# A change to a kernel

A Trainium2 kernel in raw Bass. Each change is traced through the code before it is run; then its result is given, and at the end why.

## The inputs

From the reference program:

~~~python
kernel_name = 'mk_conv_seq_d4_conv_nchw512_r2_e73aa4'
~~~

The reference program's inputs, by name, type and shape:

~~~text
x: float32 [4, 256, 32, 32]
L0_conv_Wq: float32 [32, 256]
L0_conv_bq: float32 [32]
L0_conv_Wk: float32 [32, 256]
L0_conv_bk: float32 [32]
L0_conv_Wv: float32 [256, 256]
L0_conv_bv: float32 [256]
L0_conv_gamma: float32 []
L0_conv_bn_w: float32 [256]
L0_conv_bn_b: float32 [256]
L1_conv_gamma: float32 [256]
L1_conv_beta: float32 [256]
L1_conv_qkv_w: float32 [768, 256]
L1_conv_qkv_b: float32 [768]
L1_conv_proj_w: float32 [256, 256]
L1_conv_proj_b: float32 [256]
L2_conv_gn_w: float32 [256]
L2_conv_gn_b: float32 [256]
L2_conv_qkv_w: float32 [768, 256]
L2_conv_qkv_b: float32 [768]
L2_conv_proj_w: float32 [256, 256]
L2_conv_proj_b: float32 [256]
L3_conv_norm_scale: float32 [256]
L3_conv_norm_bias: float32 [256]
L3_conv_qkv_w: float32 [768, 256]
L3_conv_qkv_b: float32 [768]
L3_conv_proj_w: float32 [256, 256]
L3_conv_proj_b: float32 [256]
~~~

## The kernel

This version passes the check below. Parts that the changes do not touch are left out, as marked.

~~~python
from contextlib import ExitStack
import concourse.bass as bass
from concourse import mybir
ALU = mybir.AluOpType
ACT = mybir.ActivationFunctionType
AX = mybir.AxisListType
F32 = mybir.dt.float32
F32R = mybir.dt.float32r
BF16 = mybir.dt.bfloat16
B, C, N = 4, 256, 1024
PART = 128
CT = C // PART
NT = N // PART
HALF = N // 2
HEADS, CH = 8, 32
QUADH = 4
GROUPS = HEADS // QUADH
K0 = C // 8
STACK = 3 * CH
EPS = 1e-5
# ... lines 21 to 29 left out
NPAR = PC["bv0"] + 2
def attention_stack(nc, x, w0, w1, w2, w3, wp1, wp2, wp3, par_d, ident_d, gmat_d, out):
    with ExitStack() as ctx:
        def sb(name, shape, dt=F32, scope=ctx):
            return scope.enter_context(nc.sbuf_tensor(name, shape, dt))
# ... lines 35 to 40 stand in the diff
        ones = sb("ones", [PART, PART])
        VAR = sb("VAR", [PART, CT])
        RSTD = sb("RSTD", [PART, CT])
        MH = sb("MH", [PART, B * CT])
        MV = sb("MV", [PART, CT, 2])
        TMP = sb("TMP", [PART, CT])
        BNS = sb("BNS", [PART, CT, B * 2, 6])
        psD = ctx.enter_context(nc.psum_tensor("psD", [PART, 2, N], F32))
        psA = ctx.enter_context(nc.psum_tensor("psA", [PART, 2, HALF], F32))
        psO = ctx.enter_context(nc.psum_tensor("psO", [PART, 2, HALF], F32))
        def par(name, n=1, p=PART):
            return PAR[0:p, PC[name]:PC[name] + n]
        x_v = x.rearrange("b (t p) n -> p b t n", p=PART)
        out_v = out.rearrange("b (t p) n -> p b t n", p=PART)
        w_dram = [w.rearrange("(t p) n -> p t n", p=PART) for w in (w0, w1, w2, w3)]
        wp_dram = [None] + [w.rearrange("(t p) n -> p t n", p=PART) for w in (wp1, wp2, wp3)]
# ... lines 57 to 62 stand in the diff
                last = e.matmul(out_ap, w, m, start=(i == 0), stop=(i == len(terms) - 1))
            return last
# ... lines 65 to 74 stand in the diff
                QH = sb("QH", [PART, 2, N], F32R, stage)
                QL = sb("QL", [PART, 2, N], F32R, stage)
                VH = sb("VH", [PART, NT, C], F32R, stage)
                VL = sb("VL", [PART, NT, C], F32R, stage)
                PR = sb("P", [PART, 2, N], F32, stage)
                PTH = sb("PTH", [PART, 2, NT, HALF], F32R, stage)
# ... lines 81 to 88 stand in the diff
                SS = sb("SS", [PART, 4], F32, stage)
                RS = sb("RS", [PART, 4], F32, stage)
                GBV = sb("GBV", [PART, CT], F32, stage)
                BNF = sb("BNF", [PART, CT, 2], F32, stage)
# ... lines 93 to 96 left out
                SCB = sb("SCB", [PART, CT, B, 2], F32, stage)
                psT = psA[:, :, :].rearrange("p a n -> p (a n)")
                def raw(layer):
                    wide = 2 * K0 + C if layer == 0 else 3 * C
                    return XN[:, 0:CT * wide].rearrange("p (t n) -> p t n", t=CT)
# ... lines 102 to 107 left out
                def one_head(layer):
# ... lines 109 to 111 left out
                    NQK = 4 if L1 else 1
                    n = f"_{layer}"
                    unit_full = sem("unit_full" + n)
                    unit_low, exp_done = sem("unit_low_taken" + n), sem("exp_done" + n)
# ... lines 116 to 119 left out
                    xn_done, xh_done, xl_done = sem("xn_done" + n), sem("xh_done" + n), sem("xl_done" + n)
                    bn_done = sem("batch_normed" + n)
                    stacked, shifted = sem("stacked" + n), sem("x_shifted" + n)
                    order = [("k", i, 0) for i in range(NQK)] + [("s", 0, 0), ("s", 1, 0)]
                    for b in range(B):
                        for i in range(NT):
# ... lines 126 to 129 left out
                            if i == 6 and b + 1 < B:
                                order += [("k", k, b + 1) for k in range(2, NQK)] + [("s", 0, b + 1)]
                            if i == 7 and b + 1 < B:
                                order.append(("s", 1, b + 1))
                            if i == 3:
                                order += [("v", 0, b), ("v", 1, b)]
# ... lines 136 to 141 stand in the diff
                    for u in order:
                        if u[0] == "s":
                            exps[u] = len(exps) + 1
                        else:
                            lows[u] = len(lows) + 1
                    highs = {u: k + 1 for k, u in enumerate(u for u in order if u[0] in "kv")}
                    def k_terms(i):
                        return (KH, KL, QH, QL)[i // 2 * 2][:, i % 2, :], (KH, KL, QH, QL)[i // 2 * 2 + 1][:, i % 2, :]
                    with nc.Block() as block:
                        @block.tensor
                        def _(e):
                            def slot_taken(u):
                                k = index[u]
                                if k >= 2:
                                    old = order[k - 2]
                                    if old[0] == "s":
                                        e.wait_ge(exp_done, exps[old])
                                    else:
                                        e.wait_ge(unit_low, lows[old])
                                return k % 2
                            def project(i, b):
# ... lines 163 to 166 left out
                                slot = slot_taken(("k", i, b))
# ... lines 168 to 186 left out
                            def scores(i, b):
# ... lines 188 to 194 left out
                                for h in range(2):
# ... lines 196 to 201 left out
                                    mm = split_products(e, psD[:, slot, mv], terms)
                                mm.then_inc(unit_full, 1)
                            def transposes(i, b):
# ... lines 205 to 207 left out
                                for s in range(NT):
                                    mm = e.transpose(psT[:, s * PART:(s + 1) * PART],
                                                     PR[:, i % 2, s * PART:(s + 1) * PART], ident[:, :])
                                mm.then_inc(t_full, 1)
                            def weigh(b, h, part):
                                t, first = part // 2, part % 2 * (NT // 2)
                                if part == 0:
                                    e.wait_ge(t_low, NT * b + 4 * h + 4)
                                    if h == 0:
                                        e.wait_ge(unit_low, lows["v", 1, b])
                                if first == 0:
                                    wait(e, av_free, CT * (2 * b + h - 1) + t + 1)
                                for s in range(first, first + NT // 2):
                                    cols = slice(t * PART, (t + 1) * PART)
                                    for k, (vv, pp) in enumerate(((VH, PTH), (VH, PTL), (VL, PTH))):
                                        mm = e.matmul(psO[:, t, :], vv[:, s, cols], pp[:, h, s, :],
# ... lines 224 to 229 stand in the diff
                                if b == h == 0:
                                    e.wait_ge(wp_low, 1)
                                for o in range(CT):
                                    cols = slice(o * PART, (o + 1) * PART)
                                    mm = split_products(e, psD[:, slot, o * HALF:(o + 1) * HALF],
                                                        [(ww[:, t, cols], aa[:, t, :])
                                                         for ww, aa in ((WPH, AH), (WPL, AH), (WPH, AL)) for t in range(CT)])
                                mm.then_inc(unit_full, 1)
# ... lines 238 to 247 left out
                            for b in range(B):
                                more = b + 1 < B
                                for i in range(NT):
# ... lines 251 to 266 left out
                                        values(0, b)
                                        values(1, b)
                                    if i >= 6 and more:
# ... lines 270 to 275 stand in the diff
                                project_out(0, B - 1)
                            weigh(B - 1, 1, 2)
                            weigh(B - 1, 1, 3)
                            if L1:
                                project_out(1, B - 1)
                        @block.vector
                        def _(e):
                            def low(i, b):
# ... lines 284 to 287 left out
                                bias = par("bqk1", 4)[:, i:i + 1] if L1 else par("bqk0", 1, p)
# ... lines 289 to 314 left out
                            def attended(b, h, c):
                                mv = slice(h * HALF, (h + 1) * HALF)
                                if L1:
                                    e.wait_ge(a_high, CT * (2 * b + h) + c + 1)
                                    e.scalar_tensor_tensor(out=AL[:, c, :], in0=psO[:, c, :], scalar=par("bv1", 2)[:, c:c + 1],
                                                           in1=AH[:, c, :].bitcast(F32), op0=ALU.add,
                                                           op1=ALU.subtract).then_inc(av_free, 1)
# ... lines 322 to 324 left out
                                e.scalar_tensor_tensor(out=X[:, b, c, mv], in0=psO[:, c, :], scalar=par("gamma0"),
                                                       in1=X[:, b, c, mv], op0=ALU.mult, op1=ALU.add).then_inc(av_free, 1)
                                e.drain()
                                e.bn_stats(BNS[:, c, 2 * b + h, :], X[:, b, c, mv])
# ... lines 329 to 334 stand in the diff
                                mv = slice(h * HALF, (h + 1) * HALF)
                                for o in range(CT):
                                    last = e.scalar_tensor_tensor(out=X[:, b, o, mv], in0=psD[:, index[u] % 2, o * HALF:(o + 1) * HALF],
                                                                  scalar=par("bp1", 2)[:, o:o + 1], in1=X[:, b, o, mv],
                                                                  op0=ALU.add, op1=ALU.add)
                                last.then_inc(unit_low, 1)
                            def input_low(b):
                                for t in range(CT):
                                    e.wait_ge(xh_done, CT * b + t + 1)
                                    if L1:
                                        e.wait_ge(xn_done, CT * b + t + 1)
                                    src = XN[:, t * N:(t + 1) * N] if L1 else X[:, b, t, :]
                                    e.tensor_tensor(XL[:, t, :], src, XH[:, t, :].bitcast(F32), ALU.subtract).then_inc(xl_done, 1)
# ... lines 348 to 416 left out
                            for b in range(B):
                                more = b + 1 < B
                                for i in range(NT):
# ... lines 420 to 431 left out
                                    transposed_low(i, b)
                                    if i == 3:
                                        values_low(0, b)
# ... lines 435 to 440 stand in the diff
                                        for k in range(min(2, NQK)):
                                            low(k, b + 1)
                                    if more and i == 6:
                                        for k in range(2, NQK):
                                            low(k, b + 1)
                                    if more and i >= 6:
# ... lines 447 to 456 left out
                        def _(e):
                            def input_high(b):
                                for t in range(CT):
                                    if b and t == 0:
                                        e.wait_ge(unit_full, index["v", 1, b - 1] + 1)
                                    if L1:
                                        e.wait_ge(bn_done, CT * b + t + 1)
                                        e.activation(XH[:, t, :], X[:, b, t, :], ACT.Identity, scale=SCB[:, t, b, 0:1],
                                                     bias=SCB[:, t, b, 1:2]).then_inc(xh_done, 1)
# ... lines 466 to 471 stand in the diff
                                p = PART if L1 else 2 * K0
                                if not L1:
                                    wait(e, stacked, 16 * STACK_DMAS * b)
                                hi = k_terms(i)[0] if L1 else KL[0:p, 0, :]
                                bias = par("bqk1", 4)[:, i:i + 1] if L1 else par("bqk0", 1, p)
                                e.activation(hi, psD[0:p, index[u] % 2, :], ACT.Identity, bias=bias).then_inc(unit_high, 1)
                            def values_high(i, b):
                                u = ("v", i, b)
                                e.wait_ge(unit_full, index[u] + 1)
# ... lines 481 to 508 left out
                            for b in range(B):
                                more = b + 1 < B
                                for i in range(NT):
# ... lines 512 to 526 left out
                                    if more and i == 6:
                                        for k in range(2, NQK):
                                            high(k, b + 1)
                                    if more and i >= 6:
# ... lines 531 to 536 stand in the diff
                        def _(e):
                            def input_low(b):
                                for t in range(CT):
                                    e.wait_ge(xh_done, CT * b + t + 1)
                                    e.wait_ge(xn_done, CT * b + t + 1)
                                    e.tensor_tensor(XL[:, t, :], XN[:, t * N:(t + 1) * N], XH[:, t, :].bitcast(F32),
                                                    ALU.subtract).then_inc(xl_done, 1)
                            def shift(b):
                                for t in range(CT):
                                    e.wait_ge(xl_done, CT * b + t + 1)
                                    e.tensor_scalar(X[:, b, t, :], X[:, b, t, :], 1.0, GBV[:, t:t + 1],
                                                    ALU.mult, ALU.add).then_inc(shifted, 1)
                            def norm(i, b):
                                g = NT * b + i
# ... lines 551 to 556 stand in the diff
                                    e.wait_ge(unit_full, index["v", 1, B - 1] + 1)
                                    e.tensor_scalar(raw(1)[:, :, C:2 * C], raw(1)[:, :, C:2 * C], C ** -0.5, 1.0,
                                                    ALU.mult, ALU.mult).then_inc(w_high[1], 1)
                                    e.wait_ge(w_high[1], 1)
                                    e.tensor_copy(WH[:, :, :], raw(1)).then_inc(w_high[1], 1)
                                elif part == 1:
                                    e.wait_ge(w_high[1], 2)
                                    e.tensor_tensor(WL[:, :, :], raw(1), WH[:, :, :].bitcast(F32), ALU.subtract).then_inc(w_low[1], 1)
                                else:
                                    e.wait_ge(wp_loaded[1], 16)
# ... lines 567 to 579 left out
                            for b in range(B):
                                more = b + 1 < B
                                for i in range(NT):
                                    if i < 7:
                                        norm(i + 1, b)
                                    elif more:
                                        norm(0, b + 1)
                                    if L1 and more and i == 4:
                                        input_low(b + 1)
                                    if not L1 and more and i == 5:
# ... lines 590 to 598 stand in the diff
                            for tile, d in ((PAR, par_d), (ident, ident_d), (gmat, gmat_d)):
                                e.dma_start(tile[:, :], d).then_inc(s_const, 16)
                            for b in range(1, B):
                                e.dma_start(X[:, b], x_v[:, b]).then_inc(x_loaded[b], 16)
                            e.wait_ge(w_low[0], 1)
                            e.dma_start(raw(1), w_dram[1]).then_inc(w_loaded[1], 16)
                            e.dma_start(raw_wp1, wp_dram[1]).then_inc(wp_loaded[1], 16)
                            for b in range(B):
                                e.wait_ge(unit_low, lows["k", 0, b])
                                if b >= 2:
                                    e.wait_ge(unit_full, index["s", NT - 1, b - 2] + 1)
                                for dst, src in stack_copies(b % 2):
                                    e.dma_start(dst, src).then_inc(stacked, 16)
                            e.wait_ge(stacked, 16 * STACK_DMAS * B)
# ... lines 613 to 624 left out
        XN_AT = 12
        HALVES_AT = {"v": (0, 1), "w": (3.5, 5), "K": (28, 29.3), "Q": (30.6, 31.9), "p": (14.5, 17.5, 20.5, 23.5),
                     "z": (34.9, 2.9)}
        BANKS = 4
        SCORE_BANKS = 3
# ... lines 630 to 636 stand in the diff
                del halves["p"]
            units = [(u, at, i) for u, ats in halves.items() for i, at in enumerate(ats)]
            if first:
                units = [x for x in units if x[0] != "z" or g == 1 and x[2] == 0]
            n = QUADH * NT * 2
# ... lines 642 to 657 left out
        UNITS = [side_units(0, True), side_units(1, True), side_units(0, False), side_units(1, False),
# ... lines 659 to 692 left out
                two_phases(r, three, three, r - B, (r + 2) % B)
            phase(NGRP - 1, 1, None, None, 4, None, three)
        def eight_heads():
# ... lines 696 to 703 stand in the diff
            QS = sb("QS", [PART, 2, QUADH, N], F32R, stage)
            V = sb("V", [PART, GROUPS, NT, PART], F32, stage)
# ... lines 706 to 748 stand in the diff
            n = "_23"
            w3_staged = SH[:, :, :].rearrange("p t n -> p (t n)")[:, 0:CT * 3 * C].rearrange("p (t n) -> p t n", t=CT)
            w3_loaded, w3_high, w3_split = sem("w3_loaded"), sem("w3_high"), sem("w3_split")
            d_full = sem("unit_full" + n)
# ... lines 753 to 760 stand in the diff
            def stacks_filled(e, G, heads=range(QUADH)):
                for q in heads:
                    wait(e, stack_dma[q], (G + 1) * STACK_DMAS * 16)
            def units_full(G, u):
                names = [x[0] for x in UNITS[2 + G % 2]]
                return base_of("all", 2 + G % 2, G // 2 - 1) + len(names) - names[::-1].index(u)
            with nc.Block() as block:
                @block.tensor
                def _(e):
                    def weigh(P, p, h, j):
# ... lines 771 to 774 left out
                        for q in range(QUADH):
                            cols = slice(CH * q, CH * q + CH)
                            mm = e.matmul(psO[cols, 0, :], V[:, p, j, cols], source[:, q, :], start=(j == 0), stop=(j == NT - 1))
                        if j < NT - DIRECT:
                            mm.then_inc(av_done, 1)
                    def sums(full, P, h):
                        for j in (NT - 1, NT - 2, NT):
# ... lines 782 to 785 left out
                            for q in range(QUADH):
                                mm = e.matmul(full[CH * q:CH * q + CH, :], ones[:, 0:CH], source[:, q, :],
# ... lines 788 to 804 left out
                    def unit(place, r, k, P, G, g, t, layers):
# ... lines 806 to 822 left out
                        elif u == "v":
                            mm = project(full, 2 * C + PART * g, i)
                        elif u == "w":
                            halves_v = [j for j, (name, _, _) in enumerate(UNITS[place]) if name == "v"]
                            all_taken(place, r, halves_v[i] + 1)
                            for n in range(NT // 2):
                                st = slice(i * HALF + n * PART, i * HALF + (n + 1) * PART)
                                mm = e.transpose(full[:, n * PART:(n + 1) * PART], VT[:, st], ident[:, :])
                        elif u == "m":
# ... lines 832 to 834 left out
                            mm = e.matmul(full, QS[0:STACK, g, q, tile * PART:(tile + 1) * PART],
                                          KS[0:STACK, g, q, h * HALF:(h + 1) * HALF], start=True, stop=True)
                        elif u == "T":
                            all_taken(place, r, k)
                            mm = e.transpose(full[0:QUADH * NT, 0:PART], MX[:, :], ident[:, :])
                        else:
                            mm = output(full, i, t, layers[3])
                        mm.then_inc(d_full, 1)
                    def phase(P, p, G, g, place, r, layers, proj=None, norm=None, norm_b=None):
                        todo = [(at, k) for k, (_, at, _) in enumerate(UNITS[place])]
                        def next_unit():
                            k = todo.pop(0)[1]
                            unit(place, r, k, P, G, g, norm if UNITS[place][k][0] == "s" else None if P is None else P * 2,
                                 layers)
                        if P is None:
# ... lines 850 to 855 stand in the diff
                            wait(e, exp_done, STEPS * P + s - (1 if p == 0 and s < 2 else SCORE_BANKS - 1))
                            e.matmul(score_bank(s, p), KS[0:STACK + 1, p, q, j * PART:(j + 1) * PART],
                                     QS[0:STACK + 1, p, q, h * HALF:(h + 1) * HALF],
# ... lines 859 to 879 left out
                def _(e):
# ... lines 881 to 889 left out
                    def add_residual(i, b, full, layer):
                        c = i // 2
                        xb = batch(b)[:, c, i % 2 * HALF:(i % 2 + 1) * HALF]
                        return e.scalar_tensor_tensor(out=xb, in0=full, scalar=par(f"bp{layer}", 2)[:, c:c + 1],
                                                      in1=xb, op0=ALU.add, op1=ALU.add)
                    def take(place, r, k, p, G, g, proj, layers):
                        u, _, i = UNITS[place][k]
# ... lines 897 to 910 left out
                        elif u == "T":
                            wait(e, row_dma, G * 16)
                            e.tensor_scalar(MROW[:, :], full[0:QUADH * NT, 0:PART], -1.0, None,
                                            ALU.mult).then_inc(vec_free, 1)
                        else:
                            add_residual(i, proj, full, layers[3]).then_inc(vec_free, 1)
# ... lines 917 to 923 stand in the diff
                                wait(e, xn_done, CT * norm)
                                norm_statistics(e, batch(norm_b)).then_inc(mean_done, 1)
                            else:
                                take(place, r, k, p, G, g, proj, layers)
# ... lines 928 to 935 left out
                def _(e):
                    def input_ready(place, r, G, norm, layers):
                        e.wait_ge(factors_done, norm + 1)
                        if place:
                            used = [u for u, _, _ in UNITS[place]].index("v") + 1
                            e.wait_ge(d_full, base_of("all", place, r) + used)
                            if layers[2] == 3:
                                stacks_filled(e, G)
                    def run(what, k, place, r, G, g, norm, norm_b, layers):
                        if what == "x":
                            c, xb = k, batch(norm_b)[:, k, :]
# ... lines 947 to 968 left out
                        else:
                            if u == "K" and i == 0:
                                stacks_filled(e, G)
                            bias = (par(f"bv{layers[0]}", 2)[:, g:g + 1] if u == "v"
                                    else par(f"bqk{layers[1]}", 4)[:, 2 * gg + which:2 * gg + which + 1])
                            e.activation(VT[:, mv] if u == "v" else SL[:, which, mv], full, ACT.Identity,
                                         bias=bias).then_inc(act_free, 1)
                    def phase(P, p, G, g, place, r, layers, proj=None, norm=None, norm_b=None):
                        events = []
                        for k, (u, at, i) in enumerate(UNITS[place]):
                            if u in "vwkqKQ":
                                step = -int(-at // 1) + 1
                                if P is not None:
                                    assert -int(-UNITS[place][k + BANKS][1] // 1) >= step
# ... lines 983 to 995 stand in the diff
                        for s in range(STEPS):
                            J = s // QUADH
                            if s % QUADH == 0:
                                wait(e, av_done, weighed(P, J - 4))
                                if J >= 4:
                                    h, j = (J - 4) // NT, (J - 4) % NT
                                    wait(e, sum_done, ADDS * (2 * P + h) + min(max(j, 1), ADDS))
                                else:
                                    wait(e, sum_done, ADDS * 2 * P)
                            if norm is not None and s == XN_AT + 3:
                                input_ready(place, r, G, norm, layers)
                            wait(e, st_full, STEPS * P + s + 1)
                            e.activation(PR[:, J % 4, (s % QUADH) * HALF:(s % QUADH + 1) * HALF], score_bank(s, p),
                                         ACT.Exp, scale=scale).then_inc(exp_done, 1)
                            while events and events[0][0] <= s:
                                assert events[0][2] != "x" or s == events[0][0] and events[0][3] * 2 + XN_AT + 3 == s
                                run(*events.pop(0)[2:], place, r, G, g, norm, norm_b, layers)
# ... lines 1013 to 1041 stand in the diff
                            e.wait_ge(xh_done, CT * norm + c + 1)
                            e.wait_ge(xn_done, CT * norm + c + 1)
                            e.tensor_tensor(XL[:, c, :], xb[:, c, :] if layer == 2 else SL[:, c, :],
                                            XH[:, c, :].bitcast(F32), ALU.subtract).then_inc(xl_done, 1)
                    def low(group, which):
                        wait(e, high_done, group * 2 + which + 1)
# ... lines 1048 to 1058 stand in the diff
                        for h in range(2):
                            for j in range(1, ADDS + 1):
                                J = h * NT + j
                                wait(e, exp_done, STEPS * P + QUADH * (J + 1))
                                if j == 1 and not (isinstance(P, int) and P == h == 0):
                                    before = [k for k, (u, _, i) in enumerate(UNITS[place]) if u == "z" and i == 1 - h][0]
                                    e.wait_ge(d_full, base_of("all", place, r) + before + 1)
                                if j > 1:
                                    wait(e, sum_done, ADDS * (2 * P + h) + j - 1)
                                e.tensor_tensor(PA[:, :], PR[:, (J - 1) % 4, :] if j == 1 else PA[:, :],
                                                PR[:, J % 4, :], ALU.add).then_inc(sum_done, 1)
                                if norm is not None and h == 0 and j == 3:
                                    input_low(norm, norm_b, layers[2])
                                if layers[0] != layers[1] and h == 0 and j == 3:
                                    e.wait_ge(w3_high, 1)
                                    e.tensor_tensor(WL[:, :, :], w3_staged, WH[:, :, :].bitcast(F32),
                                                    ALU.subtract).then_inc(w3_split, 1)
                            if G is not None and h == 0:
                                for which in range(2):
                                    low(G + 1, which)
# ... lines 1079 to 1084 stand in the diff
                        wait(e, st_full, STEPS * (G - 1))
                        for q in range(QUADH):
                            rows = slice(CH * q, CH * (q + 1))
                            for r in range(3):
                                dst = slice(CH * r, CH * (r + 1))
                                e.dma_start(KS[dst, g, q, :].bitcast(F32),
                                            (SH, SL, SH)[r][rows, 0, :]).then_inc(stack_dma[q], 16)
                                e.dma_start(QS[dst, g, q, :].bitcast(F32),
                                            (SH, SH, SL)[r][rows, 1, :]).then_inc(stack_dma[q], 16)
                        if G == NGRP // 2 - 1:
                            stacks_filled(e, G)
                            e.dma_start(w3_staged, w_dram[3]).then_inc(w3_loaded, 16)
                        if G == NGRP // 2 + 1:
                            e.wait_ge(d_full, units_full(G, "p"))
                            e.dma_start(WP[:, :, :], wp_dram[3]).then_inc(wp_loaded[3], 16)
                        b = G // 2 - 2 - B
                        if g == 0 and b >= 0:
                            e.dma_start(out_v[:, b], X[:, b]).then_inc(s_out, 16)
                        e.wait_ge(vec_free, units_taken(G, "T"))
                        e.dma_start(QS[STACK:STACK + 1, g, :, :].rearrange("p q n -> p (q n)").bitcast(F32),
                                    MROW[:, :].bitcast(F32)).then_inc(row_dma, 16)
                    e.dma_start(out_v[:, B - 2], X[:, B - 2]).then_inc(s_out, 16)
                    e.wait_ge(vec_free, TAIL["vector"] + 3 + 2 * CT)
                    e.dma_start(out_v[:, B - 1], X[:, B - 1]).then_inc(s_out, 16)
                    e.wait_ge(s_out, 16 * B)
# ... lines 1110 to 1115 left out
    gmat = np.kron(np.eye(PART // 8), np.full((8, 8), 1 / 8)).astype(np.float32)
    par = np.zeros((PART, NPAR), np.float32)
# ... lines 1118 to 1129 left out
    order = np.concatenate([np.arange(C, 2 * C), np.arange(C), np.arange(2 * C, 3 * C)])
# ... lines 1131 to 1134 left out
    norm = {1: ("gamma", "beta"), 2: ("gn_w", "gn_b"), 3: ("norm_scale", "norm_bias")}
# ... lines 1136 to 1162 left out
~~~

## The check

Each version is built for the chip and then run in the instruction-level simulator with its race detector on. The run must end, and the outputs must be finite and agree with the reference within bounds. A version can fail by a data race, a semaphore race, a deadlock, NaN or inf, wrong values, a read of memory that it has not written, or a refusal by the build. The simulator fills memory that was never written with NaN and refuses most reads of bytes that still belong to an earlier tile. The race detector takes semaphore waits and drains, with what follows from them, as order. Queue order serves between TensorE's matmuls and transposes, except in the row-tile case below; on another engine it does not order a compute instruction's write after an earlier compute instruction's read, whatever the distance. It also counts as data races, when nothing orders them, two engines on one PSUM bank and 32-partition quadrant, reads included; two matmuls from different row tiles of one tiling mode into one bank and quadrant; and two Pool instructions in which different Q7 cores both read or both write the same 16 partitions, the cores being counted from each operand's start partition. A wait on an engine's compute instruction covers its earlier compute instructions. Most reads of SBUF or PSUM bytes last written under another tensor's name are refused, padding included.

## Change 1, to the kernel above

~~~diff
--- before.py
+++ after.py
@@ -35,6 +35,13 @@
         def sem(name):
             return ctx.enter_context(nc.semaphore(name))
         X = sb("X", [PART, B, CT, N])
+        XH = sb("XH", [PART, CT, N], F32R)
+        XL = sb("XL", [PART, CT, N], F32R)
+        WH = sb("WH", [PART, CT, 3 * C], F32R)
+        WL = sb("WL", [PART, CT, 3 * C], F32R)
+        BST = sb("BST", [PART, CT, 2, 6])
+        GST = sb("GST", [PART, CT, 2])
+        SC = sb("SC", [PART, CT, 2])
         PAR = sb("PAR", [PART, NPAR])
         ident = sb("identity", [PART, PART])
         gmat = sb("group_mean", [PART, PART])
@@ -57,6 +64,9 @@
         x_loaded = [sem(f"x_loaded_{b}") for b in range(B)]
         w_loaded = [sem(f"w_loaded_{layer}") for layer in range(3)]
         wp_loaded = [None] + [sem(f"wp_loaded_{layer}") for layer in (1, 2, 3)]
+        mean_done, stat_done, factors_done = sem("means_done_23"), sem("stat_done_23"), sem("factors_done_23")
+        xn8_done, xh8_done, xl8_done = sem("xn_done_23"), sem("xh_done_23"), sem("xl_done_23")
+        w2_high, w2_split = sem("w2_high"), sem("w2_split")
         def split_products(e, out_ap, terms):
             last = None
             for i, (w, m) in enumerate(terms):
@@ -65,10 +75,36 @@
         def wait(e, s, value):
             if not isinstance(value, int) or value > 0:
                 e.wait_ge(s, value)
+        def norm_statistics(e, xb):
+            for t in range(CT):
+                for h in range(2):
+                    e.bn_stats(BST[:, t, h, :], xb[:, t, h * HALF:(h + 1) * HALF])
+            e.drain()
+            for t in range(CT):
+                last = e.bn_aggr(MV[:, t, :], BST[:, t, :, :].rearrange("p a b -> p (a b)"))
+            return last
+        def squares(e, norm):
+            e.wait_ge(mean_done, norm + 1)
+            e.tensor_tensor(TMP[:, :], MV[:, :, 0], MV[:, :, 0], ALU.mult)
+            e.tensor_copy(GST[:, :, 0], MV[:, :, 0])
+            e.drain()
+            e.tensor_tensor(GST[:, :, 1], TMP[:, :], MV[:, :, 1], ALU.add).then_inc(stat_done, 1)
+        def norm_factors_of(e, layer):
+            e.tensor_tensor(TMP[:, :], MV[:, :, 0], MV[:, :, 0], ALU.mult)
+            e.drain()
+            e.tensor_tensor(TMP[:, :], MV[:, :, 1], TMP[:, :], ALU.subtract)
+            e.drain()
+            e.tensor_scalar(VAR[:, :], TMP[:, :], 1.0, EPS, ALU.mult, ALU.add)
+            e.drain()
+            e.tensor_tensor(RSTD[:, :], VAR[:, :], MH[:, 0:CT], ALU.pow)
+            e.drain()
+            e.tensor_tensor(SC[:, :, 0], RSTD[:, :], par(f"gw{layer}", 2), ALU.mult)
+            e.drain()
+            e.tensor_tensor(TMP[:, :], MV[:, :, 0], SC[:, :, 0], ALU.mult)
+            e.drain()
+            e.tensor_tensor(SC[:, :, 1], par(f"gb{layer}", 2), TMP[:, :], ALU.subtract).then_inc(factors_done, 1)
         def single_heads():
             with ExitStack() as stage:
-                XH = sb("XH", [PART, CT, N], F32R, stage)
-                XL = sb("XL", [PART, CT, N], F32R, stage)
                 XN = sb("XN", [PART, CT * N], F32, stage)
                 KH = sb("KH", [PART, 2, N], F32R, stage)
                 KL = sb("KL", [PART, 2, N], F32R, stage)
@@ -81,8 +117,6 @@
                 PTL = sb("PTL", [PART, 2, NT, HALF], F32R, stage)
                 AH = sb("AH", [PART, CT, HALF], F32R, stage)
                 AL = sb("AL", [PART, CT, HALF], F32R, stage)
-                WH = sb("WH", [PART, CT, 3 * C], F32R, stage)
-                WL = sb("WL", [PART, CT, 3 * C], F32R, stage)
                 WPH = sb("WPH", [PART, CT, C], F32R, stage)
                 WPL = sb("WPL", [PART, CT, C], F32R, stage)
                 NM = sb("NM", [PART, 4], F32, stage)
@@ -136,6 +170,7 @@
                             if L1 and b and i in (0, 4):
                                 order.append(("p", i // 4, b - 1))
                     if L1:
+                        order.insert(order.index(("s", NT - 1, B - 1)) + 1, ("g", 0, 0))
                         order += [("p", 0, B - 1), ("p", 1, B - 1)]
                     index = {u: k for k, u in enumerate(order)}
                     lows, exps = {}, {}
@@ -224,6 +259,12 @@
                                                       start=(s == k == 0), stop=(s == NT - 1 and k == 2))
                                 if first:
                                     mm.then_inc(av_full, 1)
+                            def next_group_means():
+                                slot = slot_taken(("g", 0, 0))
+                                e.wait_ge(stat_done, 1)
+                                for t in range(CT):
+                                    mm = e.matmul(psD[:, slot, 2 * t:2 * t + 2], gmat[:, :], GST[:, t, :], start=True, stop=True)
+                                mm.then_inc(unit_full, 1)
                             def project_out(h, b):
                                 slot = slot_taken(("p", h, b))
                                 e.wait_ge(av_free, CT * (2 * b + h + 1))
@@ -270,6 +311,8 @@
                                         scores(i - 6, b + 1)
                                     if L1 and b and i in (0, 4):
                                         project_out(i // 4, b - 1)
+                                    if L1 and not more and i == 6:
+                                        next_group_means()
                             weigh(B - 1, 1, 0)
                             weigh(B - 1, 1, 1)
                             if L1:
@@ -329,6 +372,11 @@
                                 if h:
                                     e.drain()
                                     e.bn_aggr(MB[:, c, b, :], BNS[:, c, 2 * b:2 * b + 2, :].rearrange("p a b -> p (a b)"))
+                            def next_group_means():
+                                u = ("g", 0, 0)
+                                e.wait_ge(unit_full, index[u] + 1)
+                                e.tensor_copy(MV[:, :, :].rearrange("p t k -> p (t k)"),
+                                              psD[:, index[u] % 2, 0:2 * CT]).then_inc(unit_low, 1)
                             def residual(h, b):
                                 u = ("p", h, b)
                                 e.wait_ge(unit_full, index[u] + 1)
@@ -435,6 +483,11 @@
                                         values_low(1, b)
                                     if L1 and i == 4 and more:
                                         normalise(b + 1)
+                                    if L1 and i == 4 and not more:
+                                        e.wait_ge(unit_low, lows["p", 1, 0])
+                                        norm_statistics(e, X[:, 0]).then_inc(mean_done, 1)
+                                    if L1 and i == 6 and not more:
+                                        next_group_means()
                                     if not L1 and i == 4 and more:
                                         input_low(b + 1)
                                     if more and i == 5:
@@ -466,6 +519,14 @@
                                     else:
                                         e.wait_ge(x_loaded[b], 16)
                                         e.activation(XH[:, t, :], X[:, b, t, :], ACT.Copy).then_inc(xh_done, 1)
+                            def next_input():
+                                e.wait_ge(factors_done, 1)
+                                e.wait_ge(unit_full, index["v", 1, B - 1] + 1)
+                                for t in range(CT):
+                                    e.activation(XH[:, t, :], X[:, 0, t, :], ACT.Identity, scale=SC[:, t, 0:1],
+                                                 bias=SC[:, t, 1:2]).then_inc(xh8_done, 1)
+                                    e.activation(X[:, 0, t, :], X[:, 0, t, :], ACT.Identity, scale=SC[:, t, 0:1],
+                                                 bias=SC[:, t, 1:2]).then_inc(xn8_done, 1)
                             def high(i, b):
                                 u = ("k", i, b)
                                 e.wait_ge(unit_full, index[u] + 1)
@@ -531,6 +592,7 @@
                                         exponent(i - 6, b + 1)
                             if L1:
                                 attended_high(B - 1, 0, 1)
+                                next_input()
                                 attended_high(B - 1, 1, 0)
                                 attended_high(B - 1, 1, 1)
                         @block.gpsimd
@@ -551,6 +613,20 @@
                                 e.wait_ge(sum_inv, g + 1)
                                 e.tensor_scalar(PR[:, i % 2, :], PR[:, i % 2, :], RS[:, g % 4:g % 4 + 1], 1.0,
                                                 ALU.mult, ALU.mult).then_inc(normed, 1)
+                            def eight_head_weights(part):
+                                if part == 0:
+                                    e.wait_ge(w_loaded[2], 16)
+                                    e.wait_ge(unit_full, index["v", 1, B - 1] + 1)
+                                    e.tensor_copy(WH[:, :, :], raw(1)).then_inc(w2_high, 1)
+                                else:
+                                    e.wait_ge(w2_high, 1)
+                                    e.tensor_tensor(WL[:, :, :], raw(1), WH[:, :, :].bitcast(F32), ALU.subtract).then_inc(w2_split, 1)
+                            def next_input_low():
+                                for t in range(CT):
+                                    e.wait_ge(xh8_done, t + 1)
+                                    e.wait_ge(xn8_done, t + 1)
+                                    e.tensor_tensor(XL[:, t, :], X[:, 0, t, :], XH[:, t, :].bitcast(F32),
+                                                    ALU.subtract).then_inc(xl8_done, 1)
                             def next_weights(part):
                                 if part == 0:
                                     e.wait_ge(w_loaded[1], 16)
@@ -590,9 +666,20 @@
                                         shift(b + 1)
                                     if not L1 and not more and i in (4, 5, 6):
                                         next_weights(i - 4)
+                                    if L1 and not more and i == 4:
+                                        eight_head_weights(0)
+                                    if L1 and not more and i == 5:
+                                        squares(e, 0)
+                                        eight_head_weights(1)
+                            if L1:
+                                e.wait_ge(unit_low, lows["g", 0, 0])
+                                norm_factors_of(e, 2)
+                                next_input_low()
                         @block.sync
                         def _(e):
                             if L1:
+                                e.wait_ge(xl_done, CT * B)
+                                e.dma_start(raw(1), w_dram[2]).then_inc(w_loaded[2], 16)
                                 return
                             e.dma_start(raw(0), w_dram[0]).then_inc(w_loaded[0], 16)
                             e.dma_start(X[:, 0], x_v[:, 0]).then_inc(x_loaded[0], 16)
@@ -630,7 +717,7 @@
         def side_units(g, first):
             halves = dict(HALVES_AT)
             if g == 0 and first:
-                halves |= {"s": (0, 0), "k": (0.5, 0.5), "q": (0.6, 0.6), "v": (1, 1), "w": (2, 2)}
+                halves |= {"k": (0.5, 0.5), "q": (0.6, 0.6), "v": (1, 1), "w": (2, 2)}
             if g == 1:
                 halves["s"] = (2.4, 2.4)
             if g == 0 or first:
@@ -696,8 +783,6 @@
             with ExitStack() as stage:
                 eight_heads_in(stage)
         def eight_heads_in(stage):
-            XH = sb("XH_8", [PART, CT, N], F32R, stage)
-            XL = sb("XL_8", [PART, CT, N], F32R, stage)
             SH = sb("SH", [PART, 2, N], F32, stage)
             SL = sb("SL", [PART, 2, N], F32, stage)
             KS = sb("KS", [PART, 2, QUADH, N], F32R, stage)
@@ -706,43 +791,13 @@
             PR = sb("PR", [PART, 4, QUADH * HALF], F32, stage)
             PA = sb("PA", [PART, QUADH * HALF], F32, stage)
             A = sb("A", [PART, CT, N], F32, stage)
-            WH = sb("WH_8", [PART, CT, 3 * C], F32R, stage)
-            WL = sb("WL_8", [PART, CT, 3 * C], F32R, stage)
             WP = sb("WP", [PART, CT, C], F32, stage)
             VT = sb("VT", [PART, N], F32, stage)
             ST = sb("sums_turned", [PART, HALF], F32, stage)
             RT = sb("inverses_turned", [PART, HALF // CH], F32, stage)
             MX = sb("MX", [PART, 32], F32, stage)
             MROW = sb("MROW", [32, PART], F32R, stage)
-            BST = sb("BST", [PART, CT, 2, 6], F32, stage)
-            GST = sb("GST", [PART, CT, 2], F32, stage)
-            SC = sb("SC", [PART, CT, 2], F32, stage)
             MXH = BNS[:, :, :, :].rearrange("p a b c -> p (a b c)")[:, 0:2 * 32].rearrange("p (h q t) -> p h q t", h=2, q=QUADH)
-            raw2 = PR[:, 3, 0:CT * 3 * C].rearrange("p (t n) -> p t n", t=CT)
-            w2_high, w2_split = sem("w2_high"), sem("w2_split")
-            with nc.Block() as block:
-                @block.sync
-                def _(e):
-                    e.dma_start(raw2, w_dram[2]).then_inc(w_loaded[2], 16)
-                    e.dma_start(WP[:, :, :], wp_dram[2]).then_inc(wp_loaded[2], 16)
-                @block.vector
-                def _(e):
-                    e.wait_ge(w_loaded[2], 16)
-                    e.tensor_copy(WH[:, :, :], raw2).then_inc(w2_high, 1)
-                    e.wait_ge(w2_high, 1)
-                    e.tensor_tensor(WL[:, :, :], raw2, WH[:, :, :].bitcast(F32), ALU.subtract).then_inc(w2_split, 1)
-                    e.wait_ge(w2_split, 1)
-                @block.gpsimd
-                def _(e):
-                    e.memset(KS[STACK:STACK + 1].bitcast(F32), 1.0)
-            def norm_statistics(e, xb):
-                for t in range(CT):
-                    for h in range(2):
-                        e.bn_stats(BST[:, t, h, :], xb[:, t, h * HALF:(h + 1) * HALF])
-                e.drain()
-                for t in range(CT):
-                    last = e.bn_aggr(MV[:, t, :], BST[:, t, :, :].rearrange("p a b -> p (a b)"))
-                return last
             def batch(b):
                 return X[:, b] if isinstance(b, int) else X[:, bass.ds(b, 1)].rearrange("p b t n -> p (b t) n")
             scale = CH ** -0.5
@@ -753,8 +808,7 @@
             vec_free, act_free = sem("unit_taken_by_vector" + n), sem("unit_taken_by_scalar" + n)
             st_full, exp_done = sem("scores_full" + n), sem("exp_done" + n)
             av_done, sum_done, out_done = sem("av_done" + n), sem("sum_done" + n), sem("out_done" + n)
-            mean_done, stat_done, factors_done = sem("means_done" + n), sem("stat_done" + n), sem("factors_done" + n)
-            xn_done, xh_done, xl_done = sem("xn_done" + n), sem("xh_done" + n), sem("xl_done" + n)
+            xn_done, xh_done, xl_done, ones_set = xn8_done, xh8_done, xl8_done, sem("ones_row_set" + n)
             high_done, low_done, row_dma = sem("qk_high" + n), sem("qk_low" + n), sem("max_row_filled" + n)
             stack_dma = [sem(f"stack_filled{n}_head{q}") for q in range(QUADH)]
             s_out = sem("stored" + n)
@@ -850,6 +904,8 @@
                             while todo:
                                 next_unit()
                             return
+                        if isinstance(P, int) and P == 0:
+                            e.wait_ge(ones_set, 16)
                         wait(e, row_dma, (P + 1) * 16)
                         for s in range(STEPS):
                             h, j, q = s // (NT * QUADH), s // QUADH % NT, s % QUADH
@@ -917,7 +973,7 @@
                     def phase(P, p, G, g, place, r, layers, proj=None, norm=None, norm_b=None):
                         events = [(at, 0, k, "unit") for k, (u, at, i) in enumerate(UNITS[place])
                                   if u not in "vwkqKQ"]
-                        if norm is not None:
+                        if norm is not None and P is not None:
                             events.append((-1, 0, 0, "stats"))
                         for _, _, k, what in sorted(events):
                             if what == "stats":
@@ -983,13 +1039,12 @@
                                 events.append((step, 0, "unit", k))
                                 if i == 1 and u in "kqKQ":
                                     events.append((step + 1 if P is not None else step, 1, "high", k))
-                        if norm is not None:
-                            events += [(-1 if P is None else XN_AT + 3 + 2 * c, 0, "x", c) for c in range(CT)]
+                        if norm is not None and P is not None:
+                            events += [(XN_AT + 3 + 2 * c, 0, "x", c) for c in range(CT)]
                         if layers[0] != layers[1]:
                             events.append((XN_AT, 0, "weights", 0))
                         events.sort()
                         if P is None:
-                            input_ready(place, r, G, norm, layers)
                             for x in events:
                                 run(*x[2:], place, r, G, g, norm, norm_b, layers)
                             return
@@ -1013,29 +1068,11 @@
                     all_phases(e, phase)
                 @block.gpsimd
                 def _(e):
-                    def squares(norm):
-                        e.wait_ge(mean_done, norm + 1)
-                        e.tensor_tensor(TMP[:, :], MV[:, :, 0], MV[:, :, 0], ALU.mult)
-                        e.tensor_copy(GST[:, :, 0], MV[:, :, 0])
-                        e.drain()
-                        e.tensor_tensor(GST[:, :, 1], TMP[:, :], MV[:, :, 1], ALU.add).then_inc(stat_done, 1)
                     def factors(norm, place, r, layer):
                         names = [u for u, _, _ in UNITS[place]]
                         after = len(names) - names[::-1].index("s")
                         e.wait_ge(vec_free, base_of("vector", place, r) + taken(UNITS[place], after, "vector"))
-                        e.tensor_tensor(TMP[:, :], MV[:, :, 0], MV[:, :, 0], ALU.mult)
-                        e.drain()
-                        e.tensor_tensor(TMP[:, :], MV[:, :, 1], TMP[:, :], ALU.subtract)
-                        e.drain()
-                        e.tensor_scalar(VAR[:, :], TMP[:, :], 1.0, EPS, ALU.mult, ALU.add)
-                        e.drain()
-                        e.tensor_tensor(RSTD[:, :], VAR[:, :], MH[:, 0:CT], ALU.pow)
-                        e.drain()
-                        e.tensor_tensor(SC[:, :, 0], RSTD[:, :], par(f"gw{layer}", 2), ALU.mult)
-                        e.drain()
-                        e.tensor_tensor(TMP[:, :], MV[:, :, 0], SC[:, :, 0], ALU.mult)
-                        e.drain()
-                        e.tensor_tensor(SC[:, :, 1], par(f"gb{layer}", 2), TMP[:, :], ALU.subtract).then_inc(factors_done, 1)
+                        norm_factors_of(e, layer)
                     def input_low(norm, norm_b, layer):
                         xb = batch(norm_b)
                         for c in range(CT):
@@ -1048,11 +1085,10 @@
                         e.tensor_tensor(SL[:, which, :].bitcast(F32R), SL[:, which, :], SH[:, which, :],
                                         ALU.subtract).then_inc(low_done, 1)
                     def phase(P, p, G, g, place, r, layers, proj=None, norm=None, norm_b=None):
-                        if norm is not None:
-                            squares(norm)
+                        if norm is not None and P is not None:
+                            squares(e, norm)
                             factors(norm, place, r, layers[2])
                         if P is None:
-                            input_low(norm, norm_b, layers[2])
                             for which in range(4):
                                 low(which // 2, which % 2)
                             return
@@ -1079,6 +1115,9 @@
                     all_phases(e, phase)
                 @block.sync
                 def _(e):
+                    e.dma_start(KS[STACK:STACK + 1].rearrange("p g q n -> p (g q n)").bitcast(F32),
+                                ones[0:2 * QUADH * NT, :]).then_inc(ones_set, 16)
+                    e.dma_start(WP[:, :, :], wp_dram[2]).then_inc(wp_loaded[2], 16)
                     for G in range(NGRP):
                         g = G % 2
                         e.wait_ge(low_done, 2 * (G + 1))
~~~

### Trace

1. Hunks in order.
- XH, XL, WH, WL, BST, GST and SC move to the outer scope; mean/stat/factors, xn8/xh8/xl8 and w2 semaphores become shared.
- `norm_statistics`, `squares` and `norm_factors_of` become shared helpers on MV, BST, GST, TMP, VAR, RSTD and SC.
- Layer 1 gains unit `("g", 0, 0)` in `order`, with a TensorE producer into psD and a VectorE reader into MV.
- VectorE takes statistics of X[:, 0] at b=3, i=4.
- ScalarE gains `next_input`, writing XH and X[:, 0].
- Pool gains `eight_head_weights`, `squares`, `norm_factors_of` and `next_input_low`.
- Sync loads w2 into raw(1) after `xl_done`.
- `side_units(0, True)` loses "s"; the eight-head preparation block and the P=None normalisation go.
- The ones row of KS moves to sync, with `ones_set`; the WP load, on sync before too, moves from the preparation block into the main block's sync section.

2. Does the new unit keep the psD slots in order? `order.insert(order.index(("s", NT - 1, B - 1)) + 1, ("g", 0, 0))` puts g directly after the last scores, before p(0,3) and p(1,3). TensorE issues it at b=3, i=6, after the projections at i=4. `slot_taken` waits for the consumer of order[k-2]. Later p(1,3) has g as its k-2 unit and waits on `lows["g", 0, 0]`, which VectorE's `.then_inc(unit_low, 1)` supplies at i=6, ahead of the last residuals. One `unit_full` increment is made, matching one index. The exact place where s(7,3) is issued is in left-out lines.

3. Can the means arrive in a cycle? VectorE at i=4 waits `lows["p", 1, 0]`, a residual of a far earlier batch, then increments `mean_done` to 1. Pool at i=5 `squares(e, 0)` waits 1 and raises `stat_done` to 1. TensorE at i=6 waits 1, then raises `unit_full`. VectorE at i=6 copies four columns to MV and raises `unit_low`. Pool after its loop waits for it, computes SC and raises `factors_done` to 1. ScalarE waits 1 in `next_input`, after `attended_high(B - 1, 0, 1)`. Pool's remaining norm(7,3) needs sums that precede that point on ScalarE. Nothing printed closes a cycle.

4. MV is overwritten by the g copy after `squares` read it. The chain stat_done, matmul, unit_full orders it, and the increment sits on Pool's last instruction. TMP is rewritten by `norm_factors_of` only after that same chain returns through `unit_low`; inside, drains separate every dependent pair. BST passes through a drain before `bn_aggr`. These are ordered.

5. The group-mean matmuls write `psD[:, slot, 2 * t:2 * t + 2]`, t=0 then t=1, each `start=True`. Both fall in one bank. The Trainium skill's PSUM page says the second start clears the bank's written bits but not the data; neither product is accumulated further, so the four columns survive.

6. Weights: sync waits `xl_done` at CT*B = 8, so Pool has finished reading XN, then loads raw(1): 2*768 = 1536 of 2048 fp32 columns. Pool waits `w_loaded[2]` and the last v unit before overwriting WH and WL, so TensorE is done with them. The split waits on `w2_high`. No reader is overtaken in the printed lines.

7. KS ones row: destination 2*4*1024 = 8192 elements; source `ones[0:64, :]` is 64*128 = 8192. TensorE waits `ones_set` 16 before the first scores with STACK+1 rows. That closes the removed memset.

8. `next_input` on ScalarE, t=0. Wait `factors_done` 1: SC is ready, and VectorE's statistics read of X[:, 0] is ordered through `mean_done`. Wait unit_full for v(1,3): TensorE has finished with XH. First instruction: `e.activation(XH[:, t, :], X[:, 0, t, :], ...).then_inc(xh8_done, 1)` reads X[:, 0, 0, :]. Next instruction: `e.activation(X[:, 0, t, :], X[:, 0, t, :], ...).then_inc(xn8_done, 1)` writes the same 1024 columns of the same 128 partitions.
What orders that write behind the first instruction's read? The first raises xh8_done to 1, but ScalarE does not wait on it. No drain stands between them. Neither `factors_done` nor `unit_full` can cover the first activation, since both waits precede it. Other engines offer nothing: Pool's `e.wait_ge(xh8_done, t + 1)` holds Pool only. The check's rule leaves only queue order, and outside TensorE queue order does not order a write after an earlier read. At t=1 the pair repeats on X[:, 0, 1, :], reading at xh8 increment 2 and writing at xn8 increment 2, again with no wait between. The write's overlap with its own input is element by element in one instruction and is not the issue; the preceding instruction's read is.

9. Could the values nevertheless be right? The Trainium skill's PSUM page calls ScalarE's queue strict FIFO, so the numbers would probably be right, but that is issue order, and the detector counts the pair regardless. The eight-head "x" branch, which does comparable work, is left out and cannot settle it.

10. Remaining places. Pool's `next_input_low` waits both semaphores before reading XH and X. In the second stage norms start at 1: VectorE waits xn_done 2, already met by two increments, and `squares` waits mean_done 2. "s" disappears from place 0, and the bases are computed from UNITS, so printed counts follow.

11. Weighing: the rest of the change is chained through semaphores. The in-place normalisation of X[:, 0] behind an unfenced read on ScalarE is met on every schedule, at the end of the layer-1 block. The forecast is a data race there, with left-out lines as the remaining doubt.

Verdict before the run: it fails with a data race (chance of passing: 17 in 100).

### Result

The version passed the check. It also gave the right result on a Trainium2 chip.

## Why change 1 passed

A near version failed with a data race:

~~~text
RaceCondition: Serialization hazard (Pool instruction with Q7 core 0 writing SBUF partitions 96-111 then Pool instruction with Q7 core 6 writing SBUF partitions 96-111): the earlier instruction is Pool instruction #105 and engine Pool is only synchronized with Pool instructions through #104 when the current instruction issues; two Q7 cores both reading, or both writing, the same 16 SBUF partitions at the same time can corrupt data and hang the Pool engine (seen on trn2 hardware). Make the Pool engine wait for the earlier instruction's completion before it issues the current one.
Earlier instruction:
[cut]
~~~

From that version to this one:

~~~diff
--- before.py
+++ after.py
@@ -906,5 +906,5 @@
                             return
                         if isinstance(P, int) and P == 0:
-                            e.wait_ge(ones_set, 1)
+                            e.wait_ge(ones_set, 16)
                         wait(e, row_dma, (P + 1) * 16)
                         for s in range(STEPS):
@@ -1090,5 +1090,4 @@
                             factors(norm, place, r, layers[2])
                         if P is None:
-                            e.memset(KS[STACK:STACK + 1].bitcast(F32), 1.0).then_inc(ones_set, 1)
                             for which in range(4):
                                 low(which // 2, which % 2)
@@ -1117,4 +1116,6 @@
                 @block.sync
                 def _(e):
+                    e.dma_start(KS[STACK:STACK + 1].rearrange("p g q n -> p (g q n)").bitcast(F32),
+                                ones[0:2 * QUADH * NT, :]).then_inc(ones_set, 16)
                     e.dma_start(WP[:, :, :], wp_dram[2]).then_inc(wp_loaded[2], 16)
                     for G in range(NGRP):
~~~

The easiest place to break was the ones row, `KS[STACK:STACK + 1]`, with STACK = 96. The near version filled it by `e.memset(KS[STACK:STACK + 1].bitcast(F32), 1.0)` on Pool, directly before the `low` loop. Counted from start partition 96, core 0 writes partitions 96-111. `low` writes `SL[:, which, :]` from partition 0, so there core 6 writes 96-111. The message names these two cores and partitions, with the core 0 write as instruction #105 and Pool synchronized only through #104. The pair is likely the memset and the first `low`: the latter waits on `high_done`, and only TensorE waited on `ones_set`. The rule comes from the check and the message.

The passing version fills the row by a sync DMA, so no Pool compute instruction starts at 96 there. The source, `ones[0:2 * QUADH * NT, :]`, is 64 × 128 = 8192 elements, equal to the destination's 2 × 4 × 1024. TensorE's `e.wait_ge(ones_set, 16)` waits for the DMA's full count before the first matmul over `STACK + 1` rows. The original kernel's memset stood in a separate, earlier block; that block's end likely protected it.

The run also accepted the two ScalarE activations on `X[:, 0, t, :]`.

The trace in hindsight. Steps 8 and 9 went wrong on the pair ending in `.then_inc(xh8_done, 1)` and `.then_inc(xn8_done, 1)`. Step 8 took the missing wait between them for a race, and step 9 said that "the detector counts the pair regardless". The run reported nothing there and the chip gave the right result. The stated rule, that queue order does not order a write after an earlier read, does point to a report, and no printed wait or drain separates the two. What exempts the pair is therefore not settled; likely it matters that the second activation itself reads the same bytes, with the same pattern, as it writes them. Step 11's "met on every schedule" is false.

Step 7 is right in its counts, but "That closes the removed memset" checks only size and the `ones_set` wait. It never asked why a one-row Pool memset was replaced. STACK = 96 and the start partition 0 of `low`'s operands, with the check's Q7 rule, showed that risk before the run. The counts in steps 2 and 6 hold.

To carry over. When a fill of a row at a nonzero start partition moves between Pool and a DMA, count the Q7 cores from each neighbouring Pool operand's start partition and check which engine waits on the fill. An in-place ScalarE activation that follows an activation reading the same bytes with the same pattern was accepted here, so it is weak ground for a confident race forecast.
